# A change to a kernel

A Trainium2 kernel in Tile for eight cores. Each change is traced through the code before it is run; then its result is given, and at the end why.

## The inputs

From the reference program:

~~~python
kernel_name = 'mk_adaln_ffn_d1_seqx_r4_f331c0'
_drawn_inputs = setup_float32
def setup_float32(seed: int=0):
    np.random.seed(seed)
    _w = jnp.asarray
    def _rec_inputs():
        import jax
        import jax.numpy as jnp
        _rk = jax.random.key(0)
        x = -7.109e-05 + 0.9999 * jax.random.normal(jax.random.fold_in(_rk, 1), (16, 256, 256), jnp.float32)
        _lenS = 256 - jax.random.randint(jax.random.fold_in(_rk, 7), (16,), 0, max(1, 256 // 4) + 1, jnp.int32)
        _lenS2 = 256 - jax.random.randint(jax.random.fold_in(_rk, 8), (16,), 0, max(1, 256 // 4) + 1, jnp.int32)
        cond_1024 = 0.00386106 + 1.00199 * jax.random.normal(jax.random.fold_in(_rk, 11), (16, 256), jnp.float32)
        return (x, cond_1024)
    x, cond_1024 = _rec_inputs()
    def _L0_cond_setup():
        import jax, jax.numpy as jnp
        import numpy as np
        import math
        IN_F = 256
        OUT_F = 256
        B = 16
        L = 1024
        key = jax.random.key(0)
        k1, k2, k3 = jax.random.split(key, 3)
        Efou = jax.random.normal(k1, (B, L, IN_F), dtype=jnp.float32)
        y = jax.random.normal(k2, (B, IN_F), dtype=jnp.float32)
        weight = jax.random.normal(k3, (1, OUT_F, IN_F, 1), dtype=jnp.float32)
        return {'Efou': Efou, 'y': y, 'weight': weight}
    _L0_cond_all = _L0_cond_setup()
    _L0_cond_in = {k: v for k, v in _L0_cond_all.items() if k in ('weight',)}
    del _L0_cond_all
    def _L0_ffn_setup():
        import jax, jax.numpy as jnp
        import numpy as np
        NUM_EXPERTS = 8
        TOP_K = 2
        key = jax.random.key(0)
        ks = jax.random.split(key, 6)
        B, S, D, F = (2, 512, 256, 1024)
        E = NUM_EXPERTS
        sd = 1.0 / np.sqrt(D)
        sf = 1.0 / np.sqrt(F)
        return {'x': jax.random.normal(ks[0], (B, S, D), dtype=jnp.float32), 'gate_w': jax.random.normal(ks[1], (E, D), dtype=jnp.float32) * sd, 'w1': jax.random.uniform(ks[2], (F, E, D), dtype=jnp.float32, minval=-sd, maxval=sd), 'b1': jax.random.uniform(ks[3], (E, F), dtype=jnp.float32, minval=-sd, maxval=sd), 'w2': jax.random.uniform(ks[4], (D, E, F), dtype=jnp.float32, minval=-sf, maxval=sf), 'b2': jax.random.uniform(ks[5], (E, D), dtype=jnp.float32, minval=-sf, maxval=sf)}
    _L0_ffn_all = _L0_ffn_setup()
    _L0_ffn_in = {k: v for k, v in _L0_ffn_all.items() if k in ('gate_w', 'w1', 'b1', 'w2', 'b2')}
    del _L0_ffn_all
    return {'x': x, 'cond_1024': cond_1024, 'L0_cond_weight': _L0_cond_in['weight'], 'L0_ffn_gate_w': _L0_ffn_in['gate_w'], 'L0_ffn_w1': _L0_ffn_in['w1'], 'L0_ffn_b1': _L0_ffn_in['b1'], 'L0_ffn_w2': _L0_ffn_in['w2'], 'L0_ffn_b2': _L0_ffn_in['b2']}
def setup_float32(seed=0):
    import zlib
    import numpy as np
    out = dict(_drawn_inputs(seed))
    spreads = {}
    factors = {'L0_ffn_b1': 8.0, 'L0_ffn_b2': 6.725}
    for name, (base, spread) in spreads.items():
        noise = np.random.default_rng([zlib.crc32(name.encode()), seed]).standard_normal(out[name].shape)
        drawn = base * np.exp(spread * noise) if base else spread * noise
        out[name] = jnp.asarray(drawn.astype(out[name].dtype))
    for name, factor in factors.items():
        out[name] = (out[name] * factor).astype(out[name].dtype)
    return out
def setup_inputs():
    return {k: jnp.asarray(v).astype(jnp.bfloat16) for k, v in setup_float32(0).items()}
~~~

## The kernel

This version passes the check below.

~~~python
import concourse.bass as bass
from concourse import libnrt, mybir
BF = mybir.dt.bfloat16
F32 = mybir.dt.float32
ALU = mybir.AluOpType
AF = mybir.ActivationFunctionType
AX = mybir.AxisListType
GROUPS = [list(range(8))]
ALL = ("core_a", "core_b", "hbm")
WIN = ((0, 64), (0, 112), (32, 144), (48, 144))
BASE = 144
XS = 64
CHUNKS = ((0, 32), (32, 80), (80, 128), (128, 144))
KT = 16
WARM = 5
def input_shard_spec():
    return {
        "x": (ALL, None, None),
        "cond_1024": (ALL, None),
    }
def route_to_rank0(arm):
    base = arm.logical - arm.logical % 8
    dst = libnrt.PhysicalAddress.from_phys(libnrt.logical_to_physical_core_id(base, 0))
    def mask(r):
        return libnrt.get_dma_mask_from_physical(libnrt.logical_to_physical_core_id(base + r, 0), dst.phys)
    return dst, mask(arm.logical % 8), sum(mask(r).bit_count() for r in range(8))
def kernel(tc, ins, outs):
    nc = tc.nc
    PE, V, A, G = nc.tensor, nc.vector, nc.scalar, nc.gpsimd
    out = outs[0]
    x_d, y_d, w_d, g_d = ins["x"], ins["cond_1024"], ins["L0_cond_weight"], ins["L0_ffn_gate_w"]
    w1_d, b1_d, w2_d, b2_d = ins["L0_ffn_w1"], ins["L0_ffn_b1"], ins["L0_ffn_w2"], ins["L0_ffn_b2"]
    pid = nc.partition_id()
    nch = len(CHUNKS)
    with (
        tc.sbuf_pool(name="cst", bufs=1) as cst,
        tc.psum_pool(name="pmm", bufs=2) as pmm,
        tc.psum_pool(name="pl2", bufs=2) as pl2,
        tc.psum_pool(name="pac", bufs=2) as pac,
    ):
        def S(shape, dt, name):
            return cst.tile(shape, dt, name=name)
        wnat = S([128, 2, 256], BF, "wnat")
        yg = S([16, 256], BF, "yg")
        b1n = S([8, 128], BF, "b1n")
        x = S([128, 2, 2, 256], BF, "x")
        w1n = S([128, 8, 256], BF, "w1n")
        w2n = S([128, 2, 1024], BF, "w2n")
        b2a = S([8, 256], BF, "b2a")
        ident = S([128, 128], BF, "ident")
        ones = S([128, 512], BF, "ones")
        tri = S([128, 128], BF, "tri")
        iota = S([128, BASE + XS, 8], BF, "iota")
        earlier = S([128, 8, 8], F32, "earlier")
        mhalf = S([128, 4], F32, "mhalf")
        dcol = [S([128, 8, 2, hi - lo], BF, "d%d" % i) for i, (lo, hi) in enumerate(CHUNKS)]
        rcol = [S([128, 8, 2, hi - lo], BF, "r%d" % i) for i, (lo, hi) in enumerate(CHUNKS)]
        dsh = S([128, 8, 2, XS], BF, "dsh")
        rsh = S([128, 8, 2, XS], BF, "rsh")
        ysh = S([XS, 256], BF, "ysh")
        zsh = S([128, XS // KT, 256], BF, "zsh")
        ovf = S([128, 8], F32, "ovf")
        ovfs = S([128, 8, 8], F32, "ovfs")
        ngr = [(hi - lo) // KT for lo, hi in CHUNKS]
        ysb = [S([128, n, 256], BF, "y%d" % i) for i, n in enumerate(ngr)]
        zsb = [S([128, n, 256], BF, "z%d" % i) for i, n in enumerate(ngr)]
        xr = S([128, 4, 256], F32, "xr")
        ob = [S([128, 256], BF, "o%d" % t) for t in range(4)]
        fin = [S([128, 8, 256], BF, "f%d" % t) for t in range(4)]
        shared = [t[:] for t in (*rcol, *zsb, *fin, rsh, zsh, ovfs)]
        with (
            tc.collective(replica_groups=GROUPS, shared_outs=shared, sems=2 * nch + 7) as cc,
            tc.manual_schedule(),
        ):
            sems = list(cc.sems)
            nc.sync.dma_start(out=wnat[:], in_=w_d[:].rearrange("z (t p) i u -> p t (z i u)", p=128))
            nc.scalar.dma_start(out=yg[0:2, :], in_=y_d[:])
            nc.sync.dma_start(out=x[:], in_=x_d[:].rearrange("b (t p) l -> p b t l", p=128))
            nc.scalar.dma_start(out=yg[2:10, :], in_=g_d[:])
            nc.sync.dma_start(out=w1n[:], in_=w1_d[:, bass.ds(pid, 1), :].rearrange("(t p) e d -> p t (e d)", p=128))
            nc.sync.dma_start(out=w2n[:], in_=w2_d[:, bass.ds(pid, 1), :].rearrange("(t p) e f -> p t (e f)", p=128))
            nc.sync.dma_start(out=b1n[:], in_=b1_d[bass.ds(pid, 1), :].rearrange("e (c p) -> (e c) p", p=128))
            nc.sync.dma_start(out=b2a[:], in_=b2_d[:])
            tiny = S([128, 1], F32, "tiny")
            V.memset(tiny[:], 0.0)
            A.activation(tiny[:], tiny[:], AF.Exp)
            V.memset(ident[:], 0.0)
            V.memset(ones[:], 1.0)
            V.memset(mhalf[:], -0.5)
            G.affine_select(out=ident[:], in_=ident[:], compare_op=ALU.not_equal, fill=1.0, base=0, pattern=[[-1, 128]], channel_multiplier=1)
            G.affine_select(out=tri[:], in_=ones[:, 0:128], compare_op=ALU.is_ge, fill=0.0, base=0, pattern=[[1, 128]], channel_multiplier=-1)
            G.iota(iota[:], [[1, BASE + XS], [0, 8]], base=1, channel_multiplier=0, allow_small_or_imprecise_dtypes=True)
            V.memset(earlier[:], 1.0)
            G.affine_select(out=earlier[:], in_=earlier[:], compare_op=ALU.is_gt, fill=0.0, base=0, pattern=[[1, 8], [-1, 8]], channel_multiplier=0)
            pd = pmm.tile([128, 512], F32, tag="mm", name="pd")
            for _ in range(WARM):
                PE.matmul(pd[:], ones[:, 0:128], ones[:], start=True, stop=True)
            pw = pac.tile([128, 2, 256], BF, tag="ac", name="pw")
            pyg = pac.tile([128, 2, 16], BF, tag="ac", name="pyg")
            for ih in range(2):
                for ot in range(2):
                    PE.transpose(pw[:, ih, ot * 128:(ot + 1) * 128], wnat[:, ot, ih * 128:(ih + 1) * 128], ident[:])
            for ih in range(2):
                PE.transpose(pyg[:, ih, 0:10], yg[0:10, ih * 128:(ih + 1) * 128], ident[0:10, 0:10])
            wT = S([128, 2, 256], BF, "wT")
            wsq = S([128, 2, 256], BF, "wsq")
            ygT = S([128, 2, 10], F32, "ygT")
            gTb = S([128, 2, 8], BF, "gTb")
            y2 = S([128, 2, 2], BF, "y2")
            V.tensor_copy(out=wT[:], in_=pw[:])
            A.activation(wsq[:], wT[:], AF.Square)
            V.tensor_copy(out=gTb[:], in_=pyg[:, :, 2:10])
            V.tensor_copy(out=ygT[:], in_=pyg[:, :, 0:10])
            px = [pmm.tile([128, 2, 256], BF, tag="mm", name="px%d" % b) for b in range(2)]
            xT = [S([128, 2, 256], BF, "xT%d" % b) for b in range(2)]
            xy = S([128, 2, 2, 256], BF, "xy")
            for b in range(2):
                for lh in range(2):
                    for ih in range(2):
                        PE.transpose(px[b][:, lh, ih * 128:(ih + 1) * 128], x[:, b, ih, lh * 128:(lh + 1) * 128], ident[:])
            V.tensor_copy(out=xT[0][:], in_=px[0][:])
            A.copy(out=xT[1][:], in_=px[1][:])
            V.tensor_tensor(out=y2[:], in0=ygT[:, :, 0:2], in1=ygT[:, :, 0:2], op=ALU.mult)
            for ih in range(2):
                V.tensor_scalar(out=xy[:, ih, 0, :], in0=x[:, 0, ih, :], scalar1=ygT[:, ih, 0:1], scalar2=None, op0=ALU.mult)
                A.activation(xy[:, ih, 1, :], x[:, 1, ih, :], AF.Copy, scale=ygT[:, ih, 1:2])
            sma = pl2.tile([128, 4, 256], F32, tag="l2", name="sma")
            smb = pl2.tile([128, 4, 256], F32, tag="l2", name="smb")
            pv = sma[:, 0, 0:32].rearrange("p (b i e) -> p b i e", b=2, i=2)
            pl = sma[:, 2, 0:32].rearrange("p (t e) -> p t e", t=4)
            pn = smb[:, 0, 0:4].rearrange("p (o b) -> p o b", o=2)
            pp = smb[:, 2, 0:32].rearrange("p (t e) -> p t e", t=4)
            def gate_part(b):
                for ih in range(2):
                    for lh in range(2):
                        PE.matmul(pv[:, b, ih, :], xT[b][:, lh, ih * 128:(ih + 1) * 128], gTb[:, lh, :], start=(lh == 0), stop=(lh == 1))
            gate_part(0)
            for ot in range(2):
                for ih in range(2):
                    PE.matmul(pn[:, ot, :], wsq[:, ih, ot * 128:(ot + 1) * 128], y2[:, ih, :], start=(ih == 0), stop=(ih == 1))
            gate_part(1)
            nrm = S([128, 4], F32, "nrm")
            dn = S([128, 4], F32, "dn")
            V.tensor_scalar(out=nrm[:].rearrange("p (b o) -> p o b", b=2), in0=pn, scalar1=256e-8, scalar2=None, op0=ALU.add)
            G.tensor_tensor(out=dn[:], in0=nrm[:], in1=mhalf[:], op=ALU.pow)
            vy = S([128, 2, 2, 8], F32, "vy")
            vhi = S([128, 2, 2, 8], BF, "vhi")
            vlo = S([128, 2, 2, 8], BF, "vlo")
            ybc = ygT[:, :, 0:2].rearrange("p i b -> p b i").unsqueeze(3).to_broadcast([128, 2, 2, 8])
            V.tensor_tensor(out=vhi[:], in0=pv, in1=ybc, op=ALU.mult)
            V.tensor_tensor(out=vy[:], in0=pv, in1=ybc, op=ALU.mult)
            V.tensor_tensor(out=vlo[:], in0=vy[:], in1=vhi[:], op=ALU.subtract)
            for t in range(4):
                b, ot = divmod(t, 2)
                for ih in range(2):
                    PE.matmul(pl[:, t, :], wT[:, ih, ot * 128:(ot + 1) * 128], vhi[:, b, ih, :], start=(t == 0 and ih == 0), stop=False, skip_group_check=True)
            for t in range(4):
                b, ot = divmod(t, 2)
                for ih in range(2):
                    PE.matmul(pl[:, t, :], wT[:, ih, ot * 128:(ot + 1) * 128], vlo[:, b, ih, :], start=False, stop=(ih == 1), skip_group_check=True)
            srt = S([128, 4, 8], F32, "srt")
            mask = S([128, 4, 8], BF, "mask")
            posb = S([128, 4, 8], BF, "posb")
            lg = S([128, 4, 8], F32, "lg")
            ex = S([128, 4, 8], F32, "ex")
            for t in range(4):
                V.max(out=srt[:, t, :], in_=pl[:, t, :])
            V.tensor_tensor(out=mask[:], in0=pl, in1=srt[:, :, 1:2].to_broadcast([128, 4, 8]), op=ALU.is_ge)
            h = S([128, 4, 256], BF, "h")
            ph = [pac.tile([128, 2, 256], F32, tag="ac", name="ph%d" % ot) for ot in range(2)]
            for ot in range(2):
                for ih in range(2):
                    PE.matmul(ph[ot][:], wT[:, ih, ot * 128:(ot + 1) * 128], xy[:, ih, :, :], start=(ih == 0), stop=(ih == 1))
            PE.matmul(pp, tri[:], mask[:], start=True, stop=False)
            for u in range(3):
                n = 3 - u
                PE.matmul(pp[:, u + 1:4, :], ones[:, 0:128], mask[:, u, :].unsqueeze(1).to_broadcast([128, n, 8]), start=False, stop=(u == 2))
            pc = smb[:, 3, 0:8]
            for t in range(4):
                PE.matmul(pc, ones[:, 0:128], mask[:, t, :], start=(t == 0), stop=(t == 3), skip_group_check=True)
            def tokens(ot, b):
                A.activation(h[:, 2 * b + ot, :], ph[ot][:, b, :], AF.Copy, scale=dn[:, 2 * b + ot:2 * b + ot + 1])
            tokens(0, 0)
            tokens(1, 0)
            tokens(0, 1)
            tokens(1, 1)
            V.tensor_copy(out=lg[:], in_=pl)
            V.tensor_tensor(out=ex[:], in0=lg[:], in1=srt[:, :, 0:1].to_broadcast([128, 4, 8]), op=ALU.subtract)
            V.tensor_tensor(out=posb[:], in0=pp, in1=mask[:], op=ALU.mult)
            V.tensor_scalar(out=ovf[:], in0=pc, scalar1=float(BASE), scalar2=0.0, op0=ALU.subtract, op1=ALU.max)
            inc = cc.remote_dma_broadcast_einops(ovfs[:], ovf[:], remote_sem=sems[2 * nch + 6], repeat="R p f -> S p R f")
            cc_wait_ovf = inc
            w1T = S([128, 2, 1024], BF, "w1T")
            w2T = S([128, 8, 256], BF, "w2T")
            b1T = S([128, 8], F32, "b1T")
            def w1_transpose(dh):
                p1 = pmm.tile([128, 1024], BF, tag="mm", name="p1")
                for fc in range(8):
                    PE.transpose(p1[:, fc * 128:(fc + 1) * 128], w1n[:, fc, dh * 128:(dh + 1) * 128], ident[:])
                return p1
            def w2_transpose(hf):
                p2 = pac.tile([128, 4, 256], BF, tag="ac", name="p2")
                for fc in range(4):
                    for dh in range(2):
                        PE.transpose(p2[:, fc, dh * 128:(dh + 1) * 128], w2n[:, dh, (4 * hf + fc) * 128:(4 * hf + fc + 1) * 128], ident[:])
                return p2
            def w2_out(hf, p2):
                V.tensor_copy(out=w2T[:, 4 * hf:4 * hf + 4, :], in_=p2[:])
            P = [S([128, hi - lo, 8], BF, "P%d" % t) for t, (lo, hi) in enumerate(WIN)]
            def one_hot(ci, tiles=range(4)):
                lo, hi = CHUNKS[ci]
                for t in tiles:
                    wl, wh = WIN[t]
                    a, b = max(lo, wl), min(hi, wh)
                    if a < b:
                        V.tensor_tensor(out=P[t][:, a - wl:b - wl, :], in0=iota[:, a:b, :], in1=posb[:, t, :].unsqueeze(1).to_broadcast([128, b - a, 8]), op=ALU.is_equal)
            Psh = S([128, XS, 8], BF, "Psh")
            posx = S([128, 8], BF, "posx")
            offp = S([128, 8, 8], F32, "offp")
            off = S([128, 8], F32, "off")
            def one_hot_shared():
                cc.wait_inc(sems[2 * nch + 6], cc_wait_ovf, acquire=[ovfs[:]])
                V.tensor_tensor(out=offp[:], in0=ovfs[:].rearrange("p r e -> p e r"), in1=earlier[:, bass.ds(pid, 1), :].to_broadcast([128, 8, 8]), op=ALU.mult)
                V.tensor_reduce(out=off[:], in_=offp[:], axis=AX.X, op=ALU.add)
                V.tensor_tensor(out=off[:], in0=off[:], in1=posb[:, 3, :], op=ALU.add)
                V.scalar_tensor_tensor(out=posx[:], in0=posb[:, 3, :], scalar=BASE + 0.5, in1=off[:], op0=ALU.is_gt, op1=ALU.mult)
                V.tensor_tensor(out=Psh[:], in0=iota[:, BASE:BASE + XS, :], in1=posx[:].unsqueeze(1).to_broadcast([128, XS, 8]), op=ALU.is_equal)
            def gather_shared(dh):
                pg = pac.tile([128, 64, 8], F32, tag="ac", name="pg")
                PE.matmul(pg[:, 0:XS, :], h[:, 3, dh * 128:(dh + 1) * 128], Psh[:], start=True, stop=True)
                V.tensor_copy(out=dsh[:, :, dh, :], in_=pg[:, 0:XS, :].rearrange("p c e -> p e c"))
            rs = [S([128, n, 2, XS], BF, "rs%d" % n) for n in (4, 2, 1)]
            def dispatch_shared():
                inc = cc.remote_dma_broadcast_einops(
                    rsh[:].rearrange("p r a b -> p r (a b)"), dsh[:].rearrange("p r a b -> p r (a b)"),
                    remote_sem=sems[2 * nch + 4], rearrange="R p S f -> S p R f")
                cc.wait_inc(sems[2 * nch + 4], inc, acquire=[rsh[:]])
            def sum_shared():
                V.tensor_tensor(out=rs[0][:], in0=rsh[:, 0:4], in1=rsh[:, 4:8], op=ALU.add)
                V.tensor_tensor(out=rs[1][:], in0=rs[0][:, 0:2], in1=rs[0][:, 2:4], op=ALU.add)
                V.tensor_tensor(out=rs[2][:], in0=rs[1][:, 0:1], in1=rs[1][:, 1:2], op=ALU.add)
            pgt = {}
            def gather(ci, dh, pool, tag):
                lo, hi = CHUNKS[ci]
                n = hi - lo
                order = sorted((t for t, (wl, wh) in enumerate(WIN) if max(lo, wl) < min(hi, wh)), key=lambda t: (max(lo, WIN[t][0]) - min(hi, WIN[t][1]), t))
                assert WIN[order[0]][0] <= lo and WIN[order[0]][1] >= hi
                pg = pool.tile([128, 64, 8] if tag == "ac" else [128, 128, 8], F32, tag=tag, name="pg")
                pgt[ci, dh] = pg
                for k, t in enumerate(order):
                    wl, wh = WIN[t]
                    a, b = max(lo, wl), min(hi, wh)
                    PE.matmul(pg[:, a - lo:b - lo, :], h[:, t, dh * 128:(dh + 1) * 128], P[t][:, a - wl:b - wl, :], start=(k == 0), stop=(k == len(order) - 1))
            def gather_out(ci, dh, eng):
                n = CHUNKS[ci][1] - CHUNKS[ci][0]
                (A.copy if eng else V.tensor_copy)(out=dcol[ci][:, :, dh, :], in_=pgt[ci, dh][:, 0:n, :].rearrange("p c e -> p e c"))
            def dispatch(ci):
                inc = cc.remote_dma_broadcast_einops(
                    rcol[ci][:].rearrange("p r a b -> p r (a b)"), dcol[ci][:].rearrange("p r a b -> p r (a b)"),
                    remote_sem=sems[ci], rearrange="R p S f -> S p R f")
                cc.wait_inc(sems[ci], inc, acquire=[rcol[ci][:]])
            rep = S([128, 4, 8], F32, "rep")
            sm = S([128, 4], F32, "sm")
            top = S([128, 4, 8], F32, "top")
            prb = S([128, 4, 8], BF, "prb")
            def softmax():
                V.memset(srt[:, :, 2:8], 3.0e38)
                for t in range(4):
                    V.match_replace(out=rep[:, t, :], in_to_replace=srt[:, t, :], in_values=lg[:, t, :], imm_value=-3.0e38)
                V.tensor_tensor(out=top[:], in0=rep[:], in1=lg[:], op=ALU.not_equal)
                V.tensor_reduce(out=sm[:], in_=ex[:], axis=AX.X, op=ALU.add)
                V.reciprocal(sm[:], sm[:])
                V.tensor_tensor(out=ex[:], in0=ex[:], in1=sm[:].unsqueeze(2).to_broadcast([128, 4, 8]), op=ALU.mult)
                V.tensor_tensor(out=prb[:], in0=ex[:], in1=top[:], op=ALU.mult)
            prT = S([8, 4, 128], BF, "prT")
            def probs_T():
                pt = pac.tile([8, 4, 128], BF, tag="ac", name="ppT")
                for t in range(4):
                    PE.transpose(pt[:, t, :], prb[:, t, :], ident[:])
                V.tensor_copy(out=prT[:], in_=pt[:])
            one_hot(0)
            V.tensor_tensor(out=ex[:], in0=ex[:], in1=dn[:].unsqueeze(2).to_broadcast([128, 4, 8]), op=ALU.mult)
            A.activation(ex[:], ex[:], AF.Exp)
            p1a = w1_transpose(0)
            pb = pl2.tile([128, 4, 512], BF, tag="l2", name="pb")
            PE.transpose(pb[:, 0, 0:8], b1n[0:8, :], ident[0:8, 0:8])
            V.tensor_copy(out=w1T[:, 0, :], in_=p1a[:])
            gather(0, 0, pac, "ac")
            gather(0, 1, pac, "ac")
            p1b = w1_transpose(1)
            gather_out(0, 0, 0)
            gather_out(0, 1, 1)
            dispatch(0)
            A.activation(tiny[:], tiny[:], AF.Gelu_apprx_tanh)
            V.tensor_copy(out=b1T[:], in_=pb[:, 0, 0:8])
            nsh = XS // KT
            kts = [list(range(wl // KT, wh // KT)) for wl, wh in WIN]
            Sc = [S([128, len(kts[t]) + (nsh if t == 3 else 0), 128], BF, "S%d" % t) for t in range(4)]
            PWs = S([128, XS * 8], BF, "PWs")
            PW = [S([128, (wh - wl) * 8], BF, "PW%d" % t) for t, (wl, wh) in enumerate(WIN)]
            def weights(t):
                wl, wh = WIN[t]
                V.tensor_tensor(out=PW[t][:].rearrange("p (c e) -> p c e", e=8), in0=P[t][:], in1=prb[:, t, :].unsqueeze(1).to_broadcast([128, wh - wl, 8]), op=ALU.mult)
                if t == 3:
                    V.tensor_tensor(out=PWs[:].rearrange("p (c e) -> p c e", e=8), in0=Psh[:], in1=prb[:, 3, :].unsqueeze(1).to_broadcast([128, XS, 8]), op=ALU.mult)
            def weights_T_shared():
                ps = pac.tile([128, 8, 128], BF, tag="ac", name="pS")
                for k in range(nsh):
                    PE.transpose(ps[:, k, :], PWs[:, k * 128:(k + 1) * 128], ident[:])
                V.tensor_copy(out=Sc[3][:, len(kts[3]):, :], in_=ps[:, 0:nsh, :])
            def weights_T(t):
                n = len(kts[t])
                ps = pac.tile([128, 8, 128], BF, tag="ac", name="pS")
                for k in range(n):
                    PE.transpose(ps[:, k, :], PW[t][:, k * 128:(k + 1) * 128], ident[:])
                V.tensor_copy(out=Sc[t][:, 0:n, :], in_=ps[:, 0:n, :])
            hid = [S([128, 8, (hi - lo) * 8], BF, "hid%d" % i) for i, (lo, hi) in enumerate(CHUNKS)]
            l2acc = {}
            def l1(ci, fc):
                n = CHUNKS[ci][1] - CHUNKS[ci][0]
                ps = pmm.tile([128, 512], F32, tag="mm", name="ps")
                for dh in range(2):
                    PE.matmul(ps[:, 0:8 * n].rearrange("p (s c) -> p s c", s=8), w1T[:, dh, fc * 128:(fc + 1) * 128], rcol[ci][:, :, dh, :], start=(dh == 0), stop=(dh == 1))
                A.activation(hid[ci][:, fc, :].rearrange("p (c s) -> p c s", s=8), ps[:, 0:8 * n].rearrange("p (s c) -> p c s", s=8), AF.Gelu_apprx_tanh, bias=b1T[:, fc:fc + 1])
            def l2(ci, fc, groups):
                if fc == 0 and ci not in l2acc:
                    l2acc[ci] = pl2.tile([128, 4, 256], F32, tag="l2", name="po")
                for g in groups:
                    PE.matmul(l2acc[ci][:, g, :], hid[ci][:, fc, g * 128:(g + 1) * 128], w2T[:, fc, :], start=(fc == 0 and g % 2 == 0), stop=(fc == 7), skip_group_check=True)
            def l2_out(ci, g0, g1, eng):
                (A.copy if eng else V.tensor_copy)(out=ysb[ci][:, g0:g1, :], in_=l2acc[ci][:, g0:g1, :])
            hsh = S([128, 8, XS], BF, "hsh")
            def l1_shared(fc):
                ps = pmm.tile([128, 512], F32, tag="mm", name="ps")
                for dh in range(2):
                    PE.matmul(ps[:, 0:XS], w1T[:, dh, fc * 128:(fc + 1) * 128], rs[2][:, 0, dh, :], start=(dh == 0), stop=(dh == 1))
                A.activation(hsh[:, fc, :], ps[:, 0:XS], AF.Gelu_apprx_tanh, bias=b1T[:, fc:fc + 1])
            def l2_shared(fc):
                if fc == 0:
                    l2acc["sh"] = pl2.tile([128, 4, 256], F32, tag="l2", name="po")
                PE.matmul(l2acc["sh"][0:XS, 0, :], hsh[:, fc, :], w2T[:, fc, :], start=(fc == 0), stop=(fc == 7))
            def back_shared():
                V.tensor_copy(out=ysh[:, 0:144], in_=l2acc["sh"][0:XS, 0, 0:144])
                A.copy(out=ysh[:, 144:256], in_=l2acc["sh"][0:XS, 0, 144:256])
                inc = cc.remote_dma_broadcast_einops(zsh[:], ysh[:], remote_sem=sems[2 * nch + 5], repeat="R (k c) f -> S (c R) k f", sizes={"k": nsh, "c": KT})
                cc.wait_inc(sems[2 * nch + 5], inc, acquire=[zsh[:]])
            def send_back(ci):
                inc = cc.remote_dma_broadcast_einops(
                    zsb[ci][:], ysb[ci][:], remote_sem=sems[nch + ci], rearrange="R (c S) k f -> S (c R) k f", sizes={"c": 16, "S": 8, "R": 8})
                cc.wait_inc(sems[nch + ci], inc, acquire=[zsb[ci][:]])
            acc = {}
            def combine(t, kt_list, end=False):
                if t not in acc:
                    if t < 2:
                        acc[t] = pac.tile([128, 256], F32, tag="ac", name="pa")[:]
                    else:
                        pa = pac.tile([128, 2, 256], F32, tag="ac", name="pa")
                        acc[2], acc[3] = pa[:, 0], pa[:, 1]
                    for u in (2, 3) if t >= 2 else (t,):
                        PE.matmul(acc[u], prT[:, u, :], b2a[:], start=(u != 3), stop=False, skip_group_check=True)
                for kt in kt_list:
                    c = kt * KT
                    ci = next(i for i, (lo, hi) in enumerate(CHUNKS) if lo <= c < hi)
                    PE.matmul(acc[t], Sc[t][:, kt - kts[t][0], :], zsb[ci][:, (c - CHUNKS[ci][0]) // KT, :], start=False, stop=(t < 3 and kt == kts[t][-1]), skip_group_check=True)
            def combine_shared():
                for k in range(nsh):
                    PE.matmul(acc[3], Sc[3][:, len(kts[3]) + k, :], zsh[:, k, :], start=False, stop=(k == nsh - 1), skip_group_check=True)
            def finish(t):
                b, ot = divmod(t, 2)
                V.tensor_tensor(out=ob[t][:], in0=acc[t], in1=xr[:, t, :], op=ALU.add)
                for arm in tc.SwitchCoreId([mybir.EngineType.Pool, mybir.EngineType.SP], n=128):
                    dst, mask, total = route_to_rank0(arm)
                    cc.remote_dma(fin[t][:, arm.logical % 8, :], ob[t][:], remote_sem=sems[2 * nch + t], dma_engine_mask=mask, pid=dst.pnc, routing_id=dst.rid)
                    if arm.logical % 8 == 0:
                        cc.wait_inc(sems[2 * nch + t], total, acquire=[fin[t][:]])
                        nc.sync.dma_start(
                            out=out[:].rearrange("(r b) (o p) d -> b o p r d", b=2, p=128)[b, ot], in_=fin[t][:])
            bad = S([128, 4, 8], F32, "bad")
            badl = S([128, 4, 8], F32, "badl")
            pbad = S([128, 4, 8], F32, "pbad")
            nbad = S([128, 1], F32, "nbad")
            nbadb = S([128, 1], BF, "nbadb")
            flag = S([1, 1], mybir.dt.int32, "flag")
            def overflow_flag_v():
                for t, (wl, wh) in enumerate(WIN):
                    hi_pos, hi = (posx[:], BASE + XS) if t == 3 else (posb[:, t, :], wh)
                    V.scalar_tensor_tensor(out=bad[:, t, :], in0=hi_pos, scalar=hi + 0.5, in1=top[:, t, :], op0=ALU.is_gt, op1=ALU.mult)
                    if wl:
                        V.scalar_tensor_tensor(out=badl[:, t, :], in0=posb[:, t, :], scalar=wl + 0.5, in1=top[:, t, :], op0=ALU.is_lt, op1=ALU.mult)
                        V.tensor_tensor(out=bad[:, t, :], in0=bad[:, t, :], in1=badl[:, t, :], op=ALU.add)
                V.tensor_reduce(out=nbad[:], in_=bad[:].rearrange("p t e -> p (t e)"), axis=AX.X, op=ALU.add)
                V.tensor_copy(out=nbadb[:], in_=nbad[:])
                V.tensor_tensor(out=pbad[:], in0=ex[:], in1=bad[:], op=ALU.mult)
            def overflow_flag_pe():
                pf = pac.tile([1, 1], F32, tag="ac", name="pf")
                PE.matmul(pf[:], nbadb[:], ones[:, 0:1], start=True, stop=True)
                V.tensor_copy(out=flag[:], in_=pf[:])
            def overflow():
                n = nc.values_load(flag[0:1, 0:1], min_val=0, max_val=4096)
                with tc.If(n > 0):
                    hT = S([128, 2, 512], BF, "hT")
                    w1f = S([128, 8, 256], BF, "w1f")
                    w2f = S([128, 2, 1024], BF, "w2f")
                    b1f = S([128, 8], BF, "b1f")
                    b1g = S([128, 8], F32, "b1g")
                    w1g = S([128, 2, 1024], BF, "w1g")
                    w2g = S([128, 8, 256], BF, "w2g")
                    hf = S([128, 8, 512], BF, "hf")
                    pwt = S([128, 4], F32, "pwt")
                    def turn(dst, srcs):
                        pt = pac.tile([128, 4, 128], BF, tag="ac", name="pt")
                        for k, s in enumerate(srcs):
                            PE.transpose(pt[:, k, :], s, ident[:])
                        V.tensor_copy(out=dst, in_=pt[:].rearrange("p a b -> p (a b)"))
                    for dh in range(2):
                        turn(hT[:, dh, :], [h[:, t, dh * 128:(dh + 1) * 128] for t in range(4)])
                    with tc.For_i(0, 8) as e:
                        nc.sync.dma_start(out=w1f[:], in_=w1_d[:, bass.ds(e, 1), :].rearrange("(t p) e d -> p t (e d)", p=128))
                        nc.sync.dma_start(out=w2f[:], in_=w2_d[:, bass.ds(e, 1), :].rearrange("(t p) e f -> p t (e f)", p=128))
                        nc.sync.dma_start(out=b1f[:], in_=b1_d[bass.ds(e, 1), :].rearrange("e (c p) -> p (e c)", p=128))
                        V.tensor_copy(out=b1g[:], in_=b1f[:])
                        V.tensor_copy(out=pwt[:], in_=pbad[:, :, bass.ds(e, 1)].rearrange("p t e -> p (t e)"))
                        for dh in range(2):
                            for q in range(2):
                                turn(w1g[:, dh, q * 512:(q + 1) * 512], [w1f[:, 4 * q + k, dh * 128:(dh + 1) * 128] for k in range(4)])
                        for q in range(4):
                            turn(w2g[:, 2 * q:2 * q + 2, :].rearrange("p a b -> p (a b)"), [w2f[:, k % 2, (2 * q + k // 2) * 128:(2 * q + k // 2 + 1) * 128] for k in range(4)])
                        for fc in range(8):
                            p1 = pac.tile([128, 512], F32, tag="ac", name="q1")
                            for dh in range(2):
                                PE.matmul(p1[:], w1g[:, dh, fc * 128:(fc + 1) * 128], hT[:, dh, :], start=(dh == 0), stop=(dh == 1))
                            A.activation(hf[:, fc, :], p1[:], AF.Gelu_apprx_tanh, bias=b1g[:, fc:fc + 1])
                        for t in range(4):
                            p2 = pac.tile([128, 256], F32, tag="ac", name="q2")
                            for fc in range(8):
                                PE.matmul(p2[:], hf[:, fc, t * 128:(t + 1) * 128], w2g[:, fc, :], start=(fc == 0), stop=(fc == 7))
                            V.scalar_tensor_tensor(out=xr[:, t, :], in0=p2[:], scalar=pwt[:, t:t + 1], in1=xr[:, t, :], op0=ALU.mult, op1=ALU.add)
            steps = [(ci, fc) for ci in range(nch) for fc in range(8)]
            def back(ci, engs):
                for g, e in enumerate(engs):
                    l2_out(ci, g, g + 1, e)
                send_back(ci)
            def back(ci, engs):
                for g, e in enumerate(engs):
                    l2_out(ci, g, g + 1, e)
                send_back(ci)
            one_hot(1)
            V.tensor_copy(out=w1T[:, 1, :], in_=p1b[:])
            gather(1, 0, pac, "ac")
            gather_out(1, 0, 0)
            l1(0, 0)
            one_hot(2)
            gather(1, 1, pac, "ac")
            gather_out(1, 1, 0)
            dispatch(1)
            l1(0, 1)
            l1(0, 2)
            p2a = w2_transpose(0)
            w2_out(0, p2a)
            l1(0, 3)
            p2b = w2_transpose(1)
            w2_out(1, p2b)
            l1(0, 4)
            gather(2, 0, pl2, "l2")
            gather_out(2, 0, 0)
            l1(0, 5)
            gather(2, 1, pl2, "l2")
            gather_out(2, 1, 0)
            dispatch(2)
            l1(0, 6)
            l2(0, 0, (0, 1))
            l1(0, 7)
            l2(0, 1, (0, 1))
            one_hot(3)
            one_hot_shared()
            def extra(ci, fc):
                if (ci, fc) == (0, 2):
                    gather(3, 0, pac, "ac")
                    gather(3, 1, pac, "ac")
                    gather_out(3, 0, 0)
                    gather_out(3, 1, 0)
                    dispatch(3)
                if (ci, fc) == (0, 4):
                    gather_shared(0)
                    gather_shared(1)
                    dispatch_shared()
                if (ci, fc) == (0, 7):
                    back(0, (0, 0))
                    softmax()
                    weights(0)
                    weights(1)
                if (ci, fc) == (1, 1):
                    probs_T()
                    weights(2)
                    weights(3)
                    sum_shared()
                    overflow_flag_v()
                    G.tensor_copy(out=xr[:].rearrange("p t d -> p (t d)"), in_=x[:].rearrange("p b o d -> p (b o d)"))
                if (ci, fc) == (1, 2):
                    weights_T(0)
                if (ci, fc) == (1, 4):
                    weights_T(1)
                if (ci, fc) == (1, 5):
                    overflow_flag_pe()
                if (ci, fc) == (1, 6):
                    weights_T(2)
                if (ci, fc) == (1, 7):
                    back(1, (0, 1, 0))
                if ci == 2:
                    l1_shared(fc)
                if (ci, fc) == (2, 0):
                    weights_T(3)
                if (ci, fc) == (2, 1):
                    weights_T_shared()
                if (ci, fc) == (2, 2):
                    overflow()
                if (ci, fc) == (2, 4):
                    combine(0, kts[0])
                    finish(0)
                if (ci, fc) == (2, 5):
                    combine(1, range(0, 5))
                if (ci, fc) == (2, 6):
                    combine(2, range(2, 5))
                    combine(3, range(3, 5))
                if (ci, fc) == (2, 7):
                    back(2, (0, 1, 0))
            seq = [(0, fc) for fc in range(2, 8)] + [(ci, fc) for ci in range(1, nch) for fc in range(8)]
            ahead = [(ci, fc) for ci in range(1, nch) for fc in range(8)]
            ai = 0
            for ci, fc in seq:
                if (ci > 0 or fc >= 6) and ai < len(ahead):
                    l1(*ahead[ai])
                    ai += 1
                l2(ci, fc, range(ngr[ci]))
                extra(ci, fc)
            back(3, (0,))
            for fc in range(4):
                l2_shared(fc)
            combine(1, (5, 6))
            finish(1)
            for fc in range(4, 8):
                l2_shared(fc)
            back_shared()
            combine(2, (5, 6, 7))
            combine(3, (5, 6, 7))
            combine(2, (8,))
            finish(2)
            combine(3, (8,))
            combine_shared()
            finish(3)
~~~

## The check

Each version is built for the chip and then run in the instruction-level simulator with its race detector on. The run must end, and the outputs must be finite and agree with the reference within bounds. A version can fail by a data race, a semaphore race, a deadlock, NaN or inf, wrong values, a read of memory that it has not written, or a refusal by the build. The simulator fills memory that was never written with NaN and refuses most reads of bytes that still belong to an earlier tile. Tile gives a tile its slot at its first write; tiles of one tag take their slots in the order in which the code first writes them, while other ready work may be reordered; a deadlock over slots is found when the kernel is built.

## Change 1, to the kernel above

~~~diff
--- before.py
+++ after.py
@@ -10,7 +10,7 @@
 WIN = ((0, 64), (0, 112), (32, 144), (48, 144))
 BASE = 144
 XS = 64
-CHUNKS = ((0, 32), (32, 80), (80, 128), (128, 144))
+CHUNKS = ((0, 32), (32, 80), (80, 112), (112, 144))
 KT = 16
 WARM = 5
 def input_shard_spec():
@@ -198,14 +198,15 @@
                 for fc in range(8):
                     PE.transpose(p1[:, fc * 128:(fc + 1) * 128], w1n[:, fc, dh * 128:(dh + 1) * 128], ident[:])
                 return p1
+            p2 = {}
             def w2_transpose(hf):
-                p2 = pac.tile([128, 4, 256], BF, tag="ac", name="p2")
-                for fc in range(4):
+                if hf == 0:
+                    p2[0] = pl2.tile([128, 8, 256], BF, tag="l2", name="p2")
+                for fc in range(4 * hf, 4 * hf + 4):
                     for dh in range(2):
-                        PE.transpose(p2[:, fc, dh * 128:(dh + 1) * 128], w2n[:, dh, (4 * hf + fc) * 128:(4 * hf + fc + 1) * 128], ident[:])
-                return p2
-            def w2_out(hf, p2):
-                V.tensor_copy(out=w2T[:, 4 * hf:4 * hf + 4, :], in_=p2[:])
+                        PE.transpose(p2[0][:, fc, dh * 128:(dh + 1) * 128], w2n[:, dh, fc * 128:(fc + 1) * 128], ident[:])
+            def w2_out(q, eng):
+                (A.copy if eng else V.tensor_copy)(out=w2T[:, 2 * q:2 * q + 2, :], in_=p2[0][:, 2 * q:2 * q + 2, :])
             P = [S([128, hi - lo, 8], BF, "P%d" % t) for t, (lo, hi) in enumerate(WIN)]
             def one_hot(ci, tiles=range(4)):
                 lo, hi = CHUNKS[ci]
@@ -228,7 +229,7 @@
             def gather_shared(dh):
                 pg = pac.tile([128, 64, 8], F32, tag="ac", name="pg")
                 PE.matmul(pg[:, 0:XS, :], h[:, 3, dh * 128:(dh + 1) * 128], Psh[:], start=True, stop=True)
-                V.tensor_copy(out=dsh[:, :, dh, :], in_=pg[:, 0:XS, :].rearrange("p c e -> p e c"))
+                (A.copy if dh else V.tensor_copy)(out=dsh[:, :, dh, :], in_=pg[:, 0:XS, :].rearrange("p c e -> p e c"))
             rs = [S([128, n, 2, XS], BF, "rs%d" % n) for n in (4, 2, 1)]
             def dispatch_shared():
                 inc = cc.remote_dma_broadcast_einops(
@@ -330,11 +331,14 @@
             def l2_out(ci, g0, g1, eng):
                 (A.copy if eng else V.tensor_copy)(out=ysb[ci][:, g0:g1, :], in_=l2acc[ci][:, g0:g1, :])
             hsh = S([128, 8, XS], BF, "hsh")
-            def l1_shared(fc):
-                ps = pmm.tile([128, 512], F32, tag="mm", name="ps")
-                for dh in range(2):
-                    PE.matmul(ps[:, 0:XS], w1T[:, dh, fc * 128:(fc + 1) * 128], rs[2][:, 0, dh, :], start=(dh == 0), stop=(dh == 1))
-                A.activation(hsh[:, fc, :], ps[:, 0:XS], AF.Gelu_apprx_tanh, bias=b1T[:, fc:fc + 1])
+            psh = {}
+            def l1_shared():
+                psh[0] = pac.tile([128, 8, 64], F32, tag="ac", name="psh")
+                for fc in range(8):
+                    for dh in range(2):
+                        PE.matmul(psh[0][:, fc, 0:XS], w1T[:, dh, fc * 128:(fc + 1) * 128], rs[2][:, 0, dh, :], start=(dh == 0), stop=(dh == 1))
+            def gelu_shared(fc):
+                A.activation(hsh[:, fc, :], psh[0][:, fc, 0:XS], AF.Gelu_apprx_tanh, bias=b1T[:, fc:fc + 1])
             def l2_shared(fc):
                 if fc == 0:
                     l2acc["sh"] = pl2.tile([128, 4, 256], F32, tag="l2", name="po")
@@ -446,85 +450,96 @@
                 send_back(ci)
             one_hot(1)
             V.tensor_copy(out=w1T[:, 1, :], in_=p1b[:])
+            w2_transpose(0)
             gather(1, 0, pac, "ac")
             gather_out(1, 0, 0)
+            w2_transpose(1)
+            one_hot(2)
             l1(0, 0)
-            one_hot(2)
             gather(1, 1, pac, "ac")
-            gather_out(1, 1, 0)
+            gather_out(1, 1, 1)
             dispatch(1)
+            w2_out(0, 0)
+            w2_out(1, 0)
             l1(0, 1)
             l1(0, 2)
-            p2a = w2_transpose(0)
-            w2_out(0, p2a)
+            w2_out(2, 1)
+            gather(2, 0, pac, "ac")
+            gather_out(2, 0, 0)
             l1(0, 3)
-            p2b = w2_transpose(1)
-            w2_out(1, p2b)
-            l1(0, 4)
-            gather(2, 0, pl2, "l2")
-            gather_out(2, 0, 0)
-            l1(0, 5)
-            gather(2, 1, pl2, "l2")
+            w2_out(3, 1)
+            gather(2, 1, pac, "ac")
             gather_out(2, 1, 0)
             dispatch(2)
+            l1(0, 4)
+            l2(0, 0, (0, 1))
+            l1(0, 5)
+            l2(0, 1, (0, 1))
             l1(0, 6)
-            l2(0, 0, (0, 1))
+            l2(0, 2, (0, 1))
             l1(0, 7)
-            l2(0, 1, (0, 1))
+            l2(0, 3, (0, 1))
             one_hot(3)
             one_hot_shared()
             def extra(ci, fc):
-                if (ci, fc) == (0, 2):
+                if (ci, fc) == (0, 5):
                     gather(3, 0, pac, "ac")
                     gather(3, 1, pac, "ac")
                     gather_out(3, 0, 0)
                     gather_out(3, 1, 0)
                     dispatch(3)
-                if (ci, fc) == (0, 4):
-                    gather_shared(0)
-                    gather_shared(1)
-                    dispatch_shared()
                 if (ci, fc) == (0, 7):
                     back(0, (0, 0))
                     softmax()
+                if (ci, fc) == (1, 0):
+                    gather_shared(0)
                     weights(0)
+                if (ci, fc) == (1, 1):
+                    gather_shared(1)
+                    dispatch_shared()
+                    G.tensor_copy(out=xr[:].rearrange("p t d -> p (t d)"), in_=x[:].rearrange("p b o d -> p (b o d)"))
                     weights(1)
-                if (ci, fc) == (1, 1):
+                if (ci, fc) == (1, 3):
+                    weights_T(0)
+                    weights(2)
+                    overflow_flag_v()
+                if (ci, fc) == (1, 4):
                     probs_T()
-                    weights(2)
                     weights(3)
+                if (ci, fc) == (1, 5):
+                    weights_T(1)
                     sum_shared()
-                    overflow_flag_v()
-                    G.tensor_copy(out=xr[:].rearrange("p t d -> p (t d)"), in_=x[:].rearrange("p b o d -> p (b o d)"))
-                if (ci, fc) == (1, 2):
-                    weights_T(0)
-                if (ci, fc) == (1, 4):
-                    weights_T(1)
-                if (ci, fc) == (1, 5):
+                if (ci, fc) == (1, 6):
                     overflow_flag_pe()
-                if (ci, fc) == (1, 6):
-                    weights_T(2)
                 if (ci, fc) == (1, 7):
                     back(1, (0, 1, 0))
-                if ci == 2:
-                    l1_shared(fc)
+                    weights_T(2)
                 if (ci, fc) == (2, 0):
+                    l1_shared()
+                if ci == 2 and 1 <= fc <= 4:
+                    gelu_shared(2 * fc - 2)
+                    gelu_shared(2 * fc - 1)
+                if (ci, fc) == (2, 1):
                     weights_T(3)
-                if (ci, fc) == (2, 1):
-                    weights_T_shared()
                 if (ci, fc) == (2, 2):
                     overflow()
-                if (ci, fc) == (2, 4):
+                if (ci, fc) == (2, 3):
+                    weights_T_shared()
+                if (ci, fc) == (2, 5):
                     combine(0, kts[0])
                     finish(0)
-                if (ci, fc) == (2, 5):
+                if (ci, fc) == (2, 7):
+                    back(2, (0, 1))
+                if (ci, fc) == (3, 0):
                     combine(1, range(0, 5))
-                if (ci, fc) == (2, 6):
+                if (ci, fc) == (3, 2):
                     combine(2, range(2, 5))
+                if (ci, fc) == (3, 3):
                     combine(3, range(3, 5))
-                if (ci, fc) == (2, 7):
-                    back(2, (0, 1, 0))
-            seq = [(0, fc) for fc in range(2, 8)] + [(ci, fc) for ci in range(1, nch) for fc in range(8)]
+                if (ci, fc) == (3, 4):
+                    combine(1, (5, 6))
+                    finish(1)
+            seq = [(0, fc) for fc in range(4, 8)] + [(ci, fc) for ci in range(1, nch) for fc in range(8)]
             ahead = [(ci, fc) for ci in range(1, nch) for fc in range(8)]
             ai = 0
             for ci, fc in seq:
@@ -533,18 +548,14 @@
                     ai += 1
                 l2(ci, fc, range(ngr[ci]))
                 extra(ci, fc)
-            back(3, (0,))
-            for fc in range(4):
-                l2_shared(fc)
-            combine(1, (5, 6))
-            finish(1)
-            for fc in range(4, 8):
+            back(3, (0, 1))
+            for fc in range(8):
                 l2_shared(fc)
             back_shared()
-            combine(2, (5, 6, 7))
-            combine(3, (5, 6, 7))
-            combine(2, (8,))
+            combine(2, (5, 6))
+            combine(3, (5, 6))
+            combine(2, (7, 8))
             finish(2)
-            combine(3, (8,))
+            combine(3, (7, 8))
             combine_shared()
             finish(3)
~~~

### Trace

1. Hunks in order.
 - `CHUNKS` becomes 0-32, 32-80, 80-112, 112-144. `ngr` goes from 2,3,3,1 to 2,3,2,2, which resizes `dcol`, `rcol`, `ysb`, `zsb` and `hid`.
 - `w2_transpose` moves from two "ac" tiles to one "l2" tile `p2[0]`; `w2_out` becomes four quarter copies on V or A.
 - `gather_shared(1)` copies on A.
 - `l1_shared` becomes one "ac" tile `psh`, with `gelu_shared` separate.
 - The straight-line section is reordered, and `gather(2, ...)` goes to "ac".
 - `extra` is rescheduled and `seq` starts at (0,4).
 - The tail: `back(3, (0, 1))`, combines in pairs.

2. Chunk geometry. Chunk 2 (80-112) meets tiles 1, 2 and 3, each with width 32, so the sort puts t=1 first; `WIN[1]`=(0,112) satisfies the assert at exactly 112. Chunk 3 (112-144) meets tiles 2 and 3; t=2 is first and (32,144) covers it. Chunk 1 gives order 1,2,0,3, with 48 for tile 1. The leading matmul with `start` therefore covers all columns, and later tiles add subranges. The union for `P[1]` is 0-32, 32-80, 80-112: whole. `P[2]` and `P[3]` end in chunk 3. `weights(t)` reads nothing unwritten, since `one_hot(3)` precedes `extra`.

3. Sizes. `gather(2, ...)` on "ac" uses a [128,64,8] fp32 tile, 2048 B, one bank; 32 columns fit. `l1` with n=32 writes 256 fp32. Groups: 32*8/128=2 for chunks 0, 2, 3 and 3 for chunk 1. `back` calls have 2, 3, 2 and 2 entries, matching `ngr`, so every `ysb` slice is written before `send_back`. SBUF totals over chunks stay at 144 columns and 9 groups.

4. Combine indices. kt 0-1 lie in `zsb[0]`, 2-4 in `zsb[1]`, 5-6 in `zsb[2]`, 7-8 in `zsb[3]` at indices 0 and 1. Tile 0 uses kt 0-3, after `back(1)`. Tile 1 uses range(0,5) at (3,0) and (5,6) at (3,4); `zsb[2]` was sent at (2,7). Tile 2 takes 2-4, 5-6, 7-8, with `stop` at 8. Tile 3 takes 3-4, 5-6, 7-8, then the shared part. No kt is missed or doubled.

5. Is `w2T` complete for its first reads? `w2_transpose(0)` writes fc 0-3 of `p2[0]`, bytes 0-2047, bank one; `w2_transpose(1)` writes fc 4-7, bank two. `w2_out(0..3)` copy fc pairs 01, 23, 45, 67, all before `l2(0, 0, (0, 1))`. The four early `l2` calls use fc 0-3 and `seq` resumes at (0,4): fc 0-7 once each. The local `p2` inside `overflow` is an assignment in that function, so it does not disturb the dict.

6. Slots of "l2": `sma`, `smb`, `pb`, `p2`, `po` for 0, 1, 2, 3, then shared. `p2` needs `smb`, whose last readers are `posb` and `ovf` on V, written earlier than `one_hot(0)`. `po0` needs `pb`, released by the `b1T` copy. `po1` needs `p2`, released by `w2_out(3, 1)`. `po2` waits on `back(0)` at (0,7), `po3` on `back(1)` at (1,7), the shared one on `back(2)` at (2,7). Every release is written before the claim.

7. Does A or PE circle on "ac" early? The order is g(0,0), g(0,1), g(1,0), g(1,1), g(2,0), g(2,1), g(3,0), g(3,1). `gather_out(1, 1, 1)` sits on A after the gelu of `l1(0, 0)`, whose matmuls precede `gather(1, 1, ...)` on PE; that gelu does not need g(1,1). g(2,0) takes g(1,0)'s slot, freed on V. No backward edge appears. Of the dispatches, `l1(0, 0)` waits only for `dispatch(0)`, sent earlier by every core.

8. `psh` and accumulate bits. It is [128,8,64] fp32, one bank. Each fc runs dh=0 with `start=True`, then dh=1. The Trainium skill's PSUM page says the first flag clears bits over the bank, not data; each two-matmul group is finished before the next clears, so the earlier columns keep their sums. `gelu_shared` runs fc 0-1 at (2,1) up to 6-7 at (2,4): all of `hsh` is written before `l2_shared`. `rs[2]` comes from `sum_shared` at (1,5), after `dispatch_shared` at (1,1).

9. Does `psh` starve "ac"? It lives from (2,0) to (2,4). In between, `weights_T(3)` at (2,1), all the `pt`, `q1`, `q2` tiles of `overflow` at (2,2) and `weights_T_shared` at (2,3) want slots. With slots drawn from a free pool, the second slot serves them in turn: `pS` is freed by its V copy, each `pt` by `V.tensor_copy`, `q1` by the gelu, `q2` by the V accumulate, each before the next claim. Under a strict rotation, a `pt` would wait for gelu 4-7, written after `overflow`, and the build would find a deadlock. The scheduler is described as allocating from free slots, so the code closes on the first reading; this remains the riskiest place.

10. Later "ac" claims: `acc[0]` at (2,5) after gelu 7; `acc[1]` at (3,0); the pair for tiles 2 and 3 at (3,2) after `finish(0)`. `acc[1]` and the pair are then both live, and no later "ac" tile follows. In the pair, `start=(u != 3)` clears once with u=2 and u=3 overwrites clear bits.

11. Moved V, A and G work. `softmax` at (0,7) writes `prb` and `top` before `weights(0)` at (1,0) and `overflow_flag_v` at (1,3), which also needs `posx` from `one_hot_shared`, earlier. `weights_T(t)` follows `weights(t)` for 0 (1,0 to 1,3), 1 (1,1 to 1,5), 2 (1,3 to 1,7), 3 (1,4 to 2,1), and `PWs` by (2,3). `probs_T` at (1,4) precedes the combine at (2,5). The `xr` copy at (1,1) precedes `overflow` and `finish`; GpSimd there touches only SBUF. A reading PSUM and writing bf16 SBUF in `gather_shared(1)` is legal.

12. Lookahead: at (0,6), (0,7) come l1(1,0), l1(1,1), and so on, so `l1(3, 0)` falls at (2,6); `dispatch(3)` was at (0,5). `gather(3, ...)` there follows `one_hot(3)`.

13. Could cores wait in a ring? Rank 0 waits in `finish(1)` before `back(3)`. Other ranks' tile 1 needs chunks 0-2 only, sent by rank 0 at (2,7) or earlier. `finish(2)` needs `back(3)`, which rank 0 issues before its own `finish(2)`. No ring forms. Semaphore indices keep one use each: 0-3, 4-7, 8-11, 12, 13, 14, within 15.

14. Weighing. No unwritten read, wrong index or unordered access was found. The riskiest access is `psh` held across `overflow` and `weights_T_shared`; the V copies that free the other slot close it. The forecast is a pass, with a slot deadlock at build as the main alternative.

Verdict before the run: it passes the check (chance of passing: 80 in 100).

### Result

The version deadlocked.

~~~text
concourse.bass_interp.DeadlockException: Deadlock detected!
Tile pt_715 (needed by I-705, BassTileConditionalBlock from kernel.py::404) is waiting for a slot of tag 'ac' of pool 'pac' (bufs=2); only 1 of that tag's slots is held (by psh_650), but this control-flow block can't start until as many are free as its body uses.
If the tiles on a line above must be live at the same time, raise bufs= for their tag or give some of them another tag.
Core 0, ins I-865, InstMatmult from kernel.py::324 deadlocked waiting for instruction I-705, BassTileConditionalBlock from kernel.py::404 to start in instruction I-865
Core 0, ins I-866, InstMatmult from kernel.py::324 deadlocked waiting for instruction I-865, InstMatmult from kernel.py::324 to start in instruction I-866
Core 0, ins I-867, InstActivation from kernel.py::325 deadlocked waiting for instruction I-866, InstMatmult from kernel.py::324 to complete in instruction I-867
Core 0, ins I-867, InstActivation from kernel.py::325 deadlocked waiting for instruction I-705, BassTileConditionalBlock from kernel.py::404 to start in instruction I-867
Core 0, ins I-868, InstMatmult from kernel.py::330 deadlocked waiting for instruction I-866, InstMatmult from kernel.py::324 to start in instruction I-868
Core 0, ins I-869, InstMatmult from kernel.py::330 deadlocked waiting for instruction I-868, InstMatmult from kernel.py::330 to start in instruction I-869
Core 0, ins I-870, InstActivation from kernel.py::341 deadlocked waiting for instruction I-867, InstActivation from kernel.py::325 to start in instruction I-870
Core 0, ins I-871, InstActivation from kernel.py::341 deadlocked waiting for instruction I-870, InstActivation from kernel.py::341 to start in instruction I-871
Core 0, ins I-873, InstMatmult from kernel.py::310 deadlocked waiting for instruction I-722, InstMatmult from kernel.py::417 to start in instruction I-873
Core 0, ins I-873, InstMatmult from kernel.py::310 deadlocked waiting for instruction I-855, InstMatmult fro
~~~

## Trying a fix

The message says that I-705, the conditional block, cannot start until as many "ac" slots are free as its body uses; `psh_650` holds one of the two. `l1_shared()` fills `psh` at (2,0), and the gelus of (2,1) and (2,2) read only its columns 0-3. `overflow()` is traced at (2,2), so the gelus 4-7 come after the block. I-870 and I-871, line 341, likely those of (2,3), wait behind I-867, which waits for I-705: a circle. The list is cut at its end. Step 9's free second slot does not serve, since the block needs both. The move of the shared layer to one "ac" tile `psh`, held across the unmoved (2,2), set it off. A repair must put all reads of `psh` before the block. Moving `overflow()` to (2,4), after the two gelu calls there, keeps the single `psh` tile and the gelu pacing.

~~~diff
--- before.py
+++ after.py
@@ -522,5 +522,5 @@
                 if (ci, fc) == (2, 1):
                     weights_T(3)
-                if (ci, fc) == (2, 2):
+                if (ci, fc) == (2, 4):
                     overflow()
                 if (ci, fc) == (2, 3):
~~~

At (2,4) `extra` issues gelus 6 and 7 before `overflow()`, and `weights_T(3)` and `weights_T_shared()` have had their copies written, so both "ac" slots can drain before the block. The accumulator `acc[0]` is claimed only at (2,5), and `xr` is still updated before `finish(0)`. No tile or byte is added. The remaining risk is a second fault hidden by this build-time deadlock, such as another slot wait or a race in the reordered tail. Chance of passing: 88 in 100.

The patched version passed the check.

The run confirms that with `overflow()` at (2,4) the version builds and passes the check; it was not run on a chip. The patch cures the fault and keeps the whole of change 1. It gives up the block's earlier place, so the matrix work of (2,3) and (2,4) now precedes it. Writing gelus 4 to 7 before the call at (2,2) would be another place to mend. The word "must" in the try was too strong: first writing `psh` after the block, or taking it from another tag, would also keep it from holding an "ac" slot when the block starts.

## Why change 1 failed

The message states the deciding rule: a control-flow block "can't start until as many are free as its body uses". The body under `with tc.If(n > 0):` takes its `pt`, `q1` and `q2` tiles from tag "ac" of `pac`, which has `bufs=2`.

The original kernel also called `overflow()` at (2,2), but its `l1_shared` used `pmm` with tag "mm", so no "ac" tile was held across the block.

On a chip. The build stops while the instructions are being ordered, so no program exists and nothing reaches a chip.

The trace in hindsight. Step 9 went wrong. It asked the right question, "Does `psh` starve "ac"?", and saw that gelus 4 to 7 are "written after `overflow`". It closed the question with "the second slot serves them in turn", assuming that tiles inside the `If` claim slots one at a time, as in straight-line code. That was never tested against `with tc.If(n > 0):`, whose contents are scheduled as one discrete unit. Its other reading, strict rotation, named a deadlock for a different reason. Step 14 repeats the false step when it says that the V copies freeing the other slot "close it".

Step 13 is also loose: "Rank 0 waits in `finish(1)`" treats `cc.wait_inc` as holding an engine. It only declares a count; the later `nc.sync.dma_start` that reads `fin` is what waits.

To carry over. When a change lengthens a tile's life or moves it to another tag, check every `tc.If` block written between its first write and its last read: if the body uses that tag, and only for tiles first written inside it, the block needs as many slots free at its start as its body uses, not one at a time.
